# Three attention units and two mixture-of-experts layers over a batch

A Trainium2 kernel in raw Bass, and a series of changes to it. Each change is traced through the code, then its result is given.

Each batch entry runs three attention units of sixteen heads, in four quads of four, and two expert layers whose gated outputs are added into `acc`. `plans()` lays the steps out as lists, where `spread` interleaves extra steps by cost, and every engine walks the same list: a first pass, a looped middle pass and a last pass. The tensor engine writes PSUM in `work_bank`, `pair_bank` and `sum_bank`; the scalar engine does the exponentials, the GELUs and the copies into `head_sums`; the vector engine does the reductions, the gating and the adds into `acc`. `Pass` numbers the steps and hands out banks and slots, and waits on counts of `work_full`, `pair_full`, `probs_ready`, `values_done`, `scalar_done` and `vector_done` order the engines.

## The inputs

The reference program's inputs, by name, type and shape:

~~~text
L0_attn_x: float32 [4, 512, 128]
L0_attn_w_qkv: float32 [128, 384]
L0_attn_w_out: float32 [128, 128]
L0_attn_b_out: float32 [128]
L0_ffn_ln1_g: float32 [128]
L0_ffn_ln1_b: float32 [128]
L0_ffn_ln2_g: float32 [128]
L0_ffn_ln2_b: float32 [128]
L0_ffn_Wq: float32 [128, 128]
L0_ffn_bq: float32 [128]
L0_ffn_Wk: float32 [128, 128]
L0_ffn_bk: float32 [128]
L0_ffn_Wv: float32 [128, 128]
L0_ffn_bv: float32 [128]
L0_ffn_Wo: float32 [128, 128]
L0_ffn_bo: float32 [128]
L0_ffn_Wr: float32 [128, 8]
L0_ffn_br: float32 [8]
L0_ffn_e_w1: float32 [8, 128, 512]
L0_ffn_e_b1: float32 [8, 512]
L0_ffn_e_w2: float32 [8, 512, 128]
L0_ffn_e_b2: float32 [8, 128]
L1_attn_W_query: float32 [16, 128, 8]
L1_attn_W_key: float32 [16, 128, 8]
L1_attn_W_val: float32 [16, 128, 8]
L1_attn_W_out: float32 [16, 8, 128]
L1_ffn_router_w: float32 [128, 8]
L1_ffn_w_in: float32 [8, 128, 128]
L1_ffn_b_in: float32 [8, 128]
L1_ffn_w_out: float32 [8, 128, 128]
L1_ffn_b_out: float32 [8, 128]
~~~

## The kernel

This version passes the check below. Parts that the changes do not touch are left out, as marked.

~~~python
from contextlib import ExitStack
import concourse.bass as bass
from concourse import mybir
F32 = mybir.dt.float32
BF16 = mybir.dt.bfloat16
ALU = mybir.AluOpType
ACT = mybir.ActivationFunctionType
AX_X = mybir.AxisListType.X
P = 128
TILES = 4
HEADS, HD = 16, 8
QUADS, QH = 4, 4
EXPERTS = 8
EPS = 1e-5
SCALE = float(HD) ** -0.5
PARTS = 3
MAX_ROW = 96
SUM_COL = 8
MASKED = -1e30
PER = 2048
CAUSAL = (True, True, False)
COL_G1, COL_B1, COL_G2, COL_B2, COL_BQ, COL_BK, COL_EB1 = range(7)
COL_BIN = COL_EB1 + 4 * EXPERTS
N_COLS = COL_BIN + EXPERTS
ROW_BOUT, ROW_BO, ROW_BV, ROW_BR = 0, P, 2 * P, 3 * P
N_ROW = 3 * P + EXPERTS
SLOT = {(1, 0): 0, (1, 1): 1, (0, 0): 2, (0, 1): 0, (2, 0): 1, (2, 1): 2}
COST = {"max": 3, "expert_in": 17, "expert_out": 17, "scores": 5, "values": 9, "project": 9, "turn": 5,
        "heads_turn": 4, "heads_back": 4, "out_project": 9, "route": 2, "route_turn": 4, "route_bias": 9}
def spread(main, extra):
    out, done, total, n = [], 0, sum(COST.get(step[0][0], 0) for step in main), 0
    for step in main:
        while n < len(extra) and done * len(extra) >= total * (n + 0.5):
            out.append(extra[n])
            n += 1
        out.append(step)
        done += COST.get(step[0][0], 0)
    return out + extra[n:]
def now(*steps):
    return [(step, False) for step in steps]
def ahead(*steps):
    return [(step, True) for step in steps]
def maxima(u, g, of=now):
    return of(*(("max", u, g, i, k) for i in range(TILES) for k in range(len(max_chunks(u, i)))))
def window(u, g, of, before=None, early=(), extra=(), late=()):
    steps = []
    for j in range(TILES):
        for k in range(len(score_pairs(u, j))):
            steps += of(("scores", u, g, j, k))
            if k == 0 and j == 0 and before:
                steps += before
            if k == 0 and j:
                steps += of(("values", u, g, j - 1))
            if k == 0 and j == 1:
                steps += early
    return spread(steps, list(extra)) + list(late)
def plans():
    def rest(u, g, of):
        return of(("values", u, g, TILES - 1))
    def turn(u, g, of=now):
        return of(("max_turn", u, g))
    def heads(u, g, of=now):
        return of(("heads_turn", u, g))
    p = []
    p += ahead(("load",))
    p += window(1, 0, now, extra=maxima(1, 2),
                late=ahead(("stats", "x"), ("norm", "x")))
    p += window(1, 1, now, rest(1, 0, now), early=turn(1, 2) + heads(1, 0), extra=maxima(1, 3),
                late=ahead(("turn", "x"), ("project", 0, 0), ("project", 0, 1), ("project", 0, 2), ("parts", 0),
                           ("stack", 0, 0), ("stack", 0, 1)))
    p += window(1, 2, now, rest(1, 1, now), early=turn(1, 3) + heads(1, 1))
    p += window(1, 3, now, rest(1, 2, now), early=heads(1, 2), extra=maxima(0, 0, ahead), late=turn(0, 0, ahead))
    p += rest(1, 3, now) + maxima(0, 1, ahead)[:5] + heads(1, 3)
    p += maxima(0, 1, ahead)[5:] + now(("heads_back", 1)) + turn(0, 1, ahead)
    p += window(0, 0, ahead, early=now(("out_project", 1), ("stats", "a"), ("norm", "a")),
                extra=maxima(0, 2, ahead))
    p += ahead(("bias", 0), ("bias", 1))
    p += window(0, 1, ahead, rest(0, 0, ahead),
                early=now(("turn", "a")) + heads(0, 0, ahead), extra=maxima(0, 3, ahead)[:5] + now(("route", 0)),
                late=rest(0, 1, ahead) + turn(0, 2, ahead))
    mixture = []
    for e in range(EXPERTS + 1):
        if e < EXPERTS:
            mixture += now(("expert_in", 0, e, 0), ("expert_in", 0, e, 1))
        if e == 1:
            mixture += now(("route_turn", 0), ("route_bias", 0))
        if e:
            mixture += now(("expert_out", 0, e - 1, 0), ("expert_out", 0, e - 1, 1))
    p += spread(mixture, heads(0, 1, ahead) + maxima(0, 3, ahead)[5:] + turn(0, 3, ahead)
                + ahead(("stats", "h"), ("norm", "h")))
    p += now(("stats", "y"), ("norm", "y"))
    p += ahead(("turn", "h"), ("project", 1, 0), ("project", 1, 1), ("project", 1, 2), ("parts", 1))
    p += window(0, 2, ahead, early=now(("turn", "y")),
                late=now(("project", 2, 0), ("project", 2, 1), ("project", 2, 2), ("parts", 2), ("stack", 2, 0),
                         ("stack", 2, 1), ("route", 1)))
    p += window(0, 3, ahead, rest(0, 2, ahead), early=heads(0, 2, ahead), late=rest(0, 3, ahead))
    p += ahead(("stack", 1, 0))
    experts = now(("expert_in", 1, 0, 0), ("expert_in", 1, 0, 1)) + heads(0, 3, ahead)
    experts += now(("route_turn", 1)) + ahead(("heads_back", 0)) + now(("route_bias", 1)) + ahead(("out_project", 0))
    experts += now(("expert_in", 1, 1, 0), ("expert_in", 1, 1, 1), *(("expert_out", 1, 0, k) for k in range(4)))
    experts += now(*(("expert_out", 1, 1, k) for k in range(4)))
    p += spread(experts, maxima(2, 0) + turn(2, 0) + maxima(2, 1))
    p += window(2, 0, now, early=turn(2, 1), extra=maxima(2, 2))
    p += window(2, 1, now, rest(2, 0, now), early=turn(2, 2) + heads(2, 0), extra=maxima(2, 3),
                late=ahead(("stack", 1, 1)))
    p += window(2, 2, now, rest(2, 1, now), early=turn(2, 3) + heads(2, 1), extra=maxima(1, 0, ahead))
    p += window(2, 3, now, rest(2, 2, now), early=turn(1, 0, ahead) + heads(2, 2), extra=maxima(1, 1, ahead),
                late=rest(2, 3, now))
    p += heads(2, 3) + turn(1, 1, ahead) + now(("heads_back", 2), ("out_project", 2), ("store",))
    return ([step for step, is_ahead in p if is_ahead], [step for step, _ in p],
            [step for step, is_ahead in p if not is_ahead])
def score_pairs(u, j):
    width = P * (TILES - j) if CAUSAL[u] else P * TILES
    per_bank = {P: 4, 2 * P: 2}.get(width, 1)
    heads = min(QH, 2 * per_bank)
    return [(list(range(c, c + heads)), width, per_bank) for c in range(0, QH, heads)]
def max_chunks(u, i):
    keys = P * (i + 1) if CAUSAL[u] else P * TILES
    per_bank = {P: 4, 2 * P: 2}.get(keys, 1)
    return [(list(range(c, c + per_bank)), keys) for c in range(0, QH, per_bank)]
class Signal:
    def __init__(self, nc, ctx, name, step=1, first=PER, each=PER):
        self.sem = ctx.enter_context(nc.semaphore(name))
        self.step, self.n, self.first, self.each = step, 0, first, each
    def count(self):
        self.n += self.step
        return self.n
class Counts:
    def __init__(self, eng, name, signals):
        self.eng, self.k = eng, 0
        self.kinds = sorted({(sig.first, sig.each) for sig in signals})
        self.registers = [eng.alloc_register(f"{name}_count{i}") for i in range(6)]
    def begin(self, number, owned):
        self.base = {(first, each): first * min(number, 1) + each * max(number - 1, 0) for first, each in self.kinds}
        self.number, self.looped = number + 1, False
        for sig in owned:
            sig.n = 0
    def begin_looped(self, b, owned):
        self.base = {(first, each): self.eng.snap(b * each + first) for first, each in self.kinds}
        self.number, self.looped = self.eng.snap(b + 2), True
        for sig in owned:
            sig.n = 0
    def at(self, sig, n):
        base = self.base[sig.first, sig.each]
        if not self.looped:
            return base + n
        register = self.registers[self.k % len(self.registers)]
        self.k += 1
        self.eng.reg_add(register, base, n)
        return register
class Pass:
    def __init__(self, plan):
        self.plan = plan
        self.place = {step: n for n, step in enumerate(plan)}
        assert len(self.place) == len(plan)
        works = {kind: 1 for kind in ("turn", "project", "max", "max_turn", "heads_turn", "heads_back",
                                      "out_project", "route", "route_turn", "route_bias")}
        self.work, self.pair = {}, {}
        self.slot, self.slot_before = {}, {}
        self.sum, self.sum_before = {}, {}
        self.done = {}
        self.act, self.pool = {}, {}
        self.dve = {}
        self.work_freed, self.sum_freed = {}, {}
        self.stack_before = {}
        self.landed = {}
        n_act = n_pool = 0
        for step in plan:
            if step[0] == "heads_turn":
                assert self.before(("values", *step[1:], TILES - 1), step), step
            if step[0] == "max_turn":
                assert self.before(("max", *step[1:], TILES - 1, 0), step), step
            if step[0] == "scores" and not self.before(("max_turn", *step[1:3]), step):
                assert step[1] == 1 and step[2] < 2, step
        free_slots, free_sums, last = [(n, None) for n in range(3)], [(n, None) for n in range(2)], {}
        fills = {}
        self.max_quads = [step[1:] for step in plan if step[0] == "max_turn"]
        self.head_quads = [step[1:] for step in plan if step[0] == "heads_turn"]
        self.projects = [step[1] for step in plan if step[0] == "parts"]
        for step in plan:
            kind = step[0]
            if kind in works:
                self.work[step] = len(self.work)
            if kind in ("scores", "expert_in"):
                self.pair[step] = len(self.pair)
                if step[-1] == 0:
                    self.slot[step[:-1]], self.slot_before[step[:-1]] = free_slots.pop(0)
            if kind in ("values", "expert_out"):
                self.done[step] = len(self.done) + 1
                sum_id = self.sum_id(step)
                if sum_id not in self.sum:
                    self.sum[sum_id], self.sum_before[sum_id] = free_sums.pop(0)
                if kind == "values" and step[3] == TILES - 1 or kind == "expert_out" and (step[1] or step[3]):
                    free_sums.append((self.sum[sum_id], sum_id))
                if kind == "values":
                    free_slots.append((self.slot["scores", *step[1:]], step))
                elif step[3] == (1, TILES - 1)[step[1]]:
                    free_slots.append((self.slot["expert_in", step[1], step[2]], step))
            if kind == "scores":
                last[SLOT[step[1], step[2] // 2]] = step
            if kind == "stack":
                slot = SLOT[step[1:]]
                self.stack_before[step] = last.get(slot)
                fills[slot] = fills.get(slot, 0) + 1
                self.landed[step] = fills[slot]
            if kind == "project" and step[2] < 2 or kind == "route" or kind == "values" and step[3] == TILES - 1:
                n_act += 1
                self.act[step] = n_act
# ... lines 209 to 212 left out
    def sum_id(step):
        return step[:3] if step[0] == "values" or step[1] == 0 else step
    def before(self, a, b):
        return a in self.place and self.place[a] < self.place[b]
def build(nc, x, proj, w_expert_in, w_expert_out, w_in, w_out, routers, cols, row, expert_bias, out):
    BATCH = x.shape[0]
    first_pass, middle_pass, last_pass = (Pass(plan) for plan in plans())
    ctx = ExitStack()
    with ctx:
        def sb(name, shape, dt=F32):
            return ctx.enter_context(nc.sbuf_tensor(name, shape, dt))
        signals = []
        def signal(name, counts_in=None, step=1):
            first, each = (counts_in(first_pass), counts_in(middle_pass)) if counts_in else (PER, PER)
            signals.append(Signal(nc, ctx, name, step, first, each))
            return signals[-1]
# ... lines 229 to 254 left out
        part = [sb(f"part{u}", [P, 2, PARTS, TILES * P], BF16) for u in range(3)]
        rest = sb("rest", [P, 2, TILES * P])
        probs = sb("probs", [P, 3, QH, TILES * P])
        head_sums = sb("head_sums", [P, 2, TILES * P])
        heads = sb("heads", [P, TILES, P])
        inv_sum = sb("inv_sum", [P, TILES, QH])
        headsT = sb("headsT", [P, TILES * P])
# ... lines 262 to 278 left out
        psum = ctx.enter_context(nc.psum_tensor("psum", [P, 8, 512], F32))
# ... lines 280 to 282 left out
        loaded = ctx.enter_context(nc.semaphore("loaded"))
        experts_loaded = ctx.enter_context(nc.semaphore("experts_loaded"))
        made = ctx.enter_context(nc.semaphore("made"))
        cleared = ctx.enter_context(nc.semaphore("cleared"))
        arrived = {e: ctx.enter_context(nc.semaphore(f"arrived_{e}")) for e in ("pe", "act", "dve", "pool", "sp")}
        passed = {e: ctx.enter_context(nc.semaphore(f"passed_{e}")) for e in arrived}
# ... lines 289 to 295 left out
        def fills(slot):
            return lambda ps: 16 * PARTS * PARTS * sum(SLOT[step[1:]] == slot for step in ps.landed)
# ... lines 298 to 303 left out
        N_LOADS, N_EXPERT_LOADS = 5, 4
        N_MADE, N_CLEARED = 9, 10
        STACK_DMAS = PARTS * PARTS
        block = ctx.enter_context(nc.Block())
        @block.vector
        def _(eng):
# ... lines 310 to 329 left out
            def run(ps, b):
                def bank(step):
                    eng.wait_ge(work_full.sem, at(work_full, ps.work[step] + 1))
                    return work_bank[ps.work[step] % 2]
                for step in ps.plan:
# ... lines 335 to 379 left out
                    elif kind == "project" and step[2] < 2:
# ... lines 381 to 398 left out
                        else:
                            eng.tensor_tensor(rest[:, k, :], src, part[u][:, k, 0, :], ALU.subtract).then_inc(vector_done.sem, 1)
                            n = vector_done.count()
                        ps.work_freed[ps.work[step]] = n
                        ps.dve[step] = n
                    elif kind == "project":
                        u = step[1]
                        if ps.before(("values", u, QUADS - 1, TILES - 1), step):
                            eng.wait_ge(values_done.sem, at(values_done, ps.done["values", u, QUADS - 1, TILES - 1]))
                        v = bank(step).rearrange("p (t h c) -> p t h c", t=TILES, h=HEADS)
                        if u == 1:
# ... lines 410 to 427 left out
                    elif kind == "max":
# ... lines 429 to 432 left out
                        eng.tensor_reduce(neg_max[:, q % 2, hs[0]:hs[0] + len(hs), i], src, AX_X,
                                          ALU.max, negate=True).then_inc(vector_done.sem, 1)
                        n = vector_done.count()
                        ps.work_freed[ps.work[step]] = n
                        if i == TILES - 1 and k == len(max_chunks(u, i)) - 1:
# ... lines 438 to 440 left out
                            if q >= 2:
                                eng.wait_ge(work_full.sem, at(work_full, ps.work["max_turn", *ps.max_quads[q - 2]] + 1))
                            eng.tensor_copy(parts[:, 0, :], m).then_inc(vector_done.sem, 1)
                            eng.wait_ge(vector_done.sem, at(vector_done, vector_done.count()))
# ... lines 445 to 450 left out
                    elif kind == "max_turn":
# ... lines 452 to 459 left out
                        ps.dve[step] = n
                    elif kind == "heads_turn":
                        _, u, g = step
                        src = bank(step).rearrange("p (t h c) -> p t h c", t=TILES, h=QH)
                        eng.wait_ge(vector_done.sem, at(vector_done, vector_done.n))
                        eng.reciprocal(inv_sum[:, :, :], src[:, :, :, SUM_COL]).then_inc(vector_done.sem, 1)
                        eng.wait_ge(vector_done.sem, at(vector_done, vector_done.count()))
                        dst = heads[:, :, g * QH * HD:(g + 1) * QH * HD].rearrange("p t (h c) -> p t h c", h=QH)
                        inv = inv_sum[:, :, :].unsqueeze(3).to_broadcast([P, TILES, QH, HD])
                        eng.tensor_tensor(dst, src[:, :, :, 0:HD], inv, ALU.mult).then_inc(vector_done.sem, 1)
# ... lines 470 to 477 left out
                    elif kind == "out_project":
                        u = step[1]
                        dst = (x_bias, a_sum, acc)[u]
                        if ps.before(("bias", u), step):
                            eng.wait_ge(gpsimd_done.sem, at(gpsimd_done, ps.pool["bias", u]))
                        elif u == 2:
# ... lines 484 to 488 left out
                        ps.dve[step] = n
                    elif kind == "route":
                        layer = step[1]
                        src = bank(step)[:, 0:TILES * EXPERTS].rearrange("p (t e) -> p t e", t=TILES)
                        def wide(t):
                            return t[:, :].unsqueeze(2).to_broadcast([P, TILES, EXPERTS])
                        if layer == 0:
                            br = rows[:, ROW_BR:ROW_BR + EXPERTS]
                            for t in range(TILES):
# ... lines 498 to 503 left out
                        eng.wait_ge(vector_done.sem, at(vector_done, n))
                        eng.tensor_reduce(gate_s[:, :], logit[:, :, :], AX_X, ALU.max).then_inc(vector_done.sem, 1)
                        eng.wait_ge(vector_done.sem, at(vector_done, vector_done.count()))
                        eng.tensor_tensor(gate_a[:, :, :], logit[:, :, :], wide(gate_s), ALU.subtract).then_inc(vector_done.sem, 1)
                        n = vector_done.count()
                        ps.dve["logit", layer] = n
                        if layer == 0:
                            for t in range(TILES):
                                eng.max(top8[:, t, :], logit[:, t, :]).then_inc(vector_done.sem, 1)
                                n = vector_done.count()
                            eng.wait_ge(vector_done.sem, at(vector_done, n))
# ... lines 515 to 517 left out
                            eng.wait_ge(vector_done.sem, at(vector_done, vector_done.count()))
                            eng.wait_ge(scalar_done.sem, at(scalar_done, ps.act["route", 0]))
                            eng.tensor_tensor(gate_b[:, :, :], gate_b[:, :, :], gate_c[:, :, :], ALU.mult).then_inc(vector_done.sem, 1)
                            eng.wait_ge(vector_done.sem, at(vector_done, vector_done.count()))
# ... lines 522 to 527 left out
                        else:
                            eng.wait_ge(scalar_done.sem, at(scalar_done, ps.act["route", 1]))
                            eng.tensor_reduce(gate_s[:, :], gate_b[:, :, :], AX_X, ALU.add).then_inc(vector_done.sem, 1)
                            eng.wait_ge(vector_done.sem, at(vector_done, vector_done.count()))
# ... lines 532 to 536 left out
                            left = logit
                            for turn, picked in enumerate((gate_a, gate_b)):
                                eng.tensor_reduce(gate_s[:, :], left[:, :, :], AX_X, ALU.max).then_inc(vector_done.sem, 1)
                                eng.wait_ge(vector_done.sem, at(vector_done, vector_done.count()))
                                eng.tensor_tensor(gate_c[:, :, :], left[:, :, :], wide(gate_s), ALU.is_ge).then_inc(vector_done.sem, 1)
                                eng.wait_ge(vector_done.sem, at(vector_done, vector_done.count()))
                                eng.tensor_tensor(gate_c[:, :, :], gate_c[:, :, :], rank[:, :, :], ALU.mult).then_inc(vector_done.sem, 1)
                                eng.wait_ge(vector_done.sem, at(vector_done, vector_done.count()))
                                eng.tensor_reduce(gate_t[:, :], gate_c[:, :, :], AX_X, ALU.max).then_inc(vector_done.sem, 1)
                                eng.wait_ge(vector_done.sem, at(vector_done, vector_done.count()))
                                eng.tensor_tensor(picked[:, :, :], gate_c[:, :, :], wide(gate_t),
                                                             ALU.is_equal).then_inc(vector_done.sem, 1)
                                eng.wait_ge(vector_done.sem, at(vector_done, vector_done.count()))
                                if turn == 0:
                                    eng.scalar_tensor_tensor(out=top8[:, :, :], in0=picked[:, :, :],
                                                                        scalar=-2.0, in1=logit[:, :, :],
                                                                        op0=ALU.mult, op1=ALU.add).then_inc(vector_done.sem, 1)
                                    eng.wait_ge(vector_done.sem, at(vector_done, vector_done.count()))
                                    left = top8
                            eng.tensor_tensor(gate_a[:, :, :], gate_a[:, :, :], gate_b[:, :, :], ALU.add).then_inc(vector_done.sem, 1)
                            eng.wait_ge(vector_done.sem, at(vector_done, vector_done.count()))
                            eng.tensor_tensor(gate[:, :, :], gate_a[:, :, :], logit[:, :, :], ALU.mult).then_inc(vector_done.sem, 1)
                            n = vector_done.count()
                        ps.dve[step] = n
                    elif kind == "route_turn":
                        eng.tensor_copy(gateT[:, :], bank(step)[0:EXPERTS, :]).then_inc(vector_done.sem, 1)
                        n = vector_done.count()
                        ps.work_freed[ps.work[step]] = n
                        ps.dve[step] = n
                    elif kind == "route_bias":
                        eng.wait_ge(vector_done.sem, at(vector_done, ps.dve["residual"] if step[1] == 0 else ps.dve["norm", "y"]))
                        flat = acc[:, :, :].rearrange("p t c -> p (t c)")
                        eng.tensor_tensor(flat, bank(step), flat, ALU.add).then_inc(vector_done.sem, 1)
                        n = vector_done.count()
                        ps.work_freed[ps.work[step]] = n
                        ps.dve[step] = n
                    elif kind == "expert_out":
                        _, layer, e, k = step
                        if layer == 0 and k == 0:
                            continue
                        expert = e if layer == 0 else 4 * e + k
                        eng.wait_ge(values_done.sem, at(values_done, ps.done[step]))
                        src = sum_bank[ps.sum[ps.sum_id(step)]]
                        eng.wait_ge(vector_done.sem, at(vector_done, vector_done.n))
                        for t in range(TILES):
                            eng.scalar_tensor_tensor(
                                out=acc[:, t, :], in0=src[:, t * P:(t + 1) * P],
                                scalar=gate[:, t, expert:expert + 1], in1=acc[:, t, :],
                                op0=ALU.mult, op1=ALU.add).then_inc(vector_done.sem, 1)
                            n = vector_done.count()
                        ps.sum_freed[ps.sum_id(step)] = n
                        ps.dve[step] = n
                eng.wait_ge(vector_done.sem, at(vector_done, vector_done.n))
                eng.sem_inc(vector_done.sem, PER - vector_done.n)
                eng.sem_inc(arrived["dve"], 1)
                eng.wait_ge(arrived["pe"], counts.number)
                eng.sem_inc(passed["dve"], 1)
                eng.wait_ge(arrived["act"], counts.number)
                eng.sem_inc(passed["dve"], 1)
                eng.wait_ge(arrived["pool"], counts.number)
                eng.sem_inc(passed["dve"], 1)
                eng.wait_ge(arrived["sp"], counts.number)
                eng.sem_inc(passed["dve"], 1)
            counts.begin(0, owned)
            run(first_pass, 0)
            with eng.Fori(0, BATCH - 1) as b:
                counts.begin_looped(b, owned)
                run(middle_pass, b)
            counts.begin(BATCH, owned)
            run(last_pass, BATCH - 1)
        @block.scalar
        def _(eng):
            eng.wait_ge(loaded, 16 * N_LOADS)
            counts = Counts(eng, "act", signals)
            at = counts.at
            owned = (scalar_done, probs_ready)
            def run(ps, b):
                for step in ps.plan:
                    kind = step[0]
                    if kind == "project" and step[2] < 2:
                        _, u, k = step
                        eng.wait_ge(vector_done.sem, at(vector_done, ps.dve[step]))
                        eng.activation(part[u][:, k, 1, :], rest[:, k, :], ACT.Copy).then_inc(scalar_done.sem, 1)
                        assert scalar_done.count() == ps.act[step]
                    elif kind == "scores":
                        _, u, g, j, k = step
                        hs, width, per_bank = score_pairs(u, j)[k]
                        n = ps.pair[step]
                        reader = ps.slot_before[step[:-1]]
                        if k == 0 and reader:
                            eng.wait_ge(values_done.sem, at(values_done, ps.done[reader]))
                        eng.wait_ge(pair_full.sem, at(pair_full, n + 1))
# ... lines 629 to 634 left out
                        eng.activation(dst, src, ACT.Exp, scale=SCALE).then_inc(probs_ready.sem, 1)
                        assert probs_ready.count() == n + 1
                    elif kind == "values" and step[3] == TILES - 1:
                        _, u, g, j = step
                        eng.wait_ge(values_done.sem, at(values_done, ps.done[step]))
                        q = ps.head_quads.index((u, g))
                        if q >= 2:
                            eng.wait_ge(work_full.sem, at(work_full, ps.work["heads_turn", *ps.head_quads[q - 2]] + 1))
                        eng.activation(head_sums[:, q % 2, :], sum_bank[ps.sum[ps.sum_id(step)]],
                                       ACT.Copy).then_inc(scalar_done.sem, 1)
                        assert scalar_done.count() == ps.act[step]
                    elif kind == "route":
                        eng.wait_ge(vector_done.sem, at(vector_done, ps.dve["logit", step[1]]))
                        eng.activation(gate_b[:, :, :], gate_a[:, :, :], ACT.Exp).then_inc(scalar_done.sem, 1)
                        assert scalar_done.count() == ps.act[step]
                    elif kind == "expert_in":
                        _, layer, e, k = step
                        n = ps.pair[step]
                        reader = ps.slot_before[step[:-1]]
                        if k == 0 and reader:
                            eng.wait_ge(values_done.sem, at(values_done, ps.done[reader]))
                        eng.wait_ge(pair_full.sem, at(pair_full, n + 1))
                        for f in range(2):
                            c = (COL_BIN if layer else COL_EB1) + 4 * e + 2 * k + f
                            ins = eng.activation(probs[:, ps.slot[step[:-1]], 2 * k + f, :], pair_bank[n % 2][:, f, :],
                                                 ACT.Gelu_apprx_tanh if layer else ACT.Gelu, bias=col[:, c:c + 1])
                        ins.then_inc(probs_ready.sem, 1)
                        assert probs_ready.count() == n + 1
                eng.wait_ge(scalar_done.sem, at(scalar_done, scalar_done.n))
                eng.sem_inc(scalar_done.sem, PER - scalar_done.n)
# ... lines 665 to 683 left out
        def _(eng):
# ... lines 685 to 690 left out
            def run(ps, b):
                def bank(step):
                    n = ps.work[step]
                    if n >= 2:
                        eng.wait_ge(vector_done.sem, at(vector_done, ps.work_freed[n - 2]))
                    return work_bank[n % 2]
                def pair(step):
                    n = ps.pair[step]
                    if n >= 2:
                        eng.wait_ge(probs_ready.sem, at(probs_ready, n - 1))
                    return pair_bank[n % 2]
                for step in ps.plan:
                    kind = step[0]
                    if kind == "turn":
                        src = hn if step[1] in ("h", "a") else xn
                        eng.wait_ge(vector_done.sem, at(vector_done, ps.dve["norm", step[1]]))
# ... lines 707 to 711 left out
                    elif kind == "project":
                        _, u, k = step
                        src = hT if u == 1 else xT
                        eng.wait_ge(vector_done.sem, at(vector_done, ps.dve["turn", ("x", "h", "y")[u]]))
                        dst = bank(step)
                        if k < 2:
# ... lines 718 to 790 left out
                    elif kind == "heads_turn":
                        _, u, g = step
                        eng.wait_ge(scalar_done.sem, at(scalar_done, ps.act["values", u, g, TILES - 1]))
                        q = ps.head_quads.index((u, g))
                        dst = bank(step)
# ... lines 796 to 800 left out
                    elif kind == "heads_back":
                        eng.wait_ge(vector_done.sem, at(vector_done, ps.dve["heads_turn", step[1], QUADS - 1]))
                        dst = bank(step)
                        for t in range(TILES):
# ... lines 805 to 815 left out
                    elif kind == "route":
                        src = hT if step[1] == 0 else xT
                        eng.wait_ge(vector_done.sem, at(vector_done, ps.dve["turn", "a" if step[1] == 0 else "y"]))
                        dst = bank(step)
                        for t in range(TILES):
# ... lines 821 to 824 left out
                    elif kind == "route_turn":
                        eng.wait_ge(vector_done.sem, at(vector_done, ps.dve["route", step[1]]))
                        dst = bank(step)
                        for t in range(TILES):
# ... lines 829 to 849 left out
                    elif kind == "expert_out":
# ... lines 851 to 858 left out
                        if k == 0:
                            eng.wait_ge(probs_ready.sem, at(probs_ready, ps.pair["expert_in", layer, e, 1] + 1))
                        dst = sum_bank[ps.sum[sum_id]]
                        middle = probs[:, ps.slot["expert_in", layer, e]]
# ... lines 863 to 1053 left out
def kernel(**inputs):
# ... lines 1055 to 1058 left out
    D = a["L0_attn_x"].shape[2]
    def by_channel(w):
        return w.reshape(*w.shape[:-1], 2, HEADS // 2, HD).swapaxes(-1, -2).reshape(w.shape)
    def of_heads(w):
        return w.transpose(1, 0, 2).reshape(D, D)
# ... lines 1064 to 1087 left out
    args = [nc.dram_tensor(name, value.shape, F32, kind="ExternalInput").ap() for name, value in arrays.items()]
    out = nc.dram_tensor("out", arrays["x"].shape, F32, kind="ExternalOutput").ap()
# ... lines 1090 to 1093 left out
~~~

## The check

Each version is built for the chip and then run in the instruction-level simulator with its race detector on. The run must end, and the outputs must be finite and agree with the reference within bounds. A version can fail by a data race (a PSUM bank conflict among them), a semaphore race, a deadlock, NaN or inf, wrong values, a read of memory that it has not written, or a refusal by the build. The simulator fills memory that was never written with NaN and refuses most reads of bytes that still belong to an earlier tile.

## Change 1, to the kernel above

~~~diff
--- before.py
+++ after.py
@@ -572,13 +572,13 @@
                         ps.dve[step] = n
                     elif kind == "expert_out":
                         _, layer, e, k = step
-                        if layer == 0 and k == 0:
-                            continue
+                        if layer and k == 0 and e == 0 or not layer and e == 0 and k == 0:
+                            eng.wait_ge(vector_done.sem, at(vector_done, ps.dve["route_bias", layer]))
                         expert = e if layer == 0 else 4 * e + k
                         eng.wait_ge(values_done.sem, at(values_done, ps.done[step]))
                         src = sum_bank[ps.sum[ps.sum_id(step)]]
                         eng.wait_ge(vector_done.sem, at(vector_done, vector_done.n))
-                        for t in range(TILES):
+                        for t in range(TILES) if layer else range(2 * k, 2 * k + 2):
                             eng.scalar_tensor_tensor(
                                 out=acc[:, t, :], in0=src[:, t * P:(t + 1) * P],
                                 scalar=gate[:, t, expert:expert + 1], in1=acc[:, t, :],
~~~

For layer 0, the vector engine's `expert_out` step no longer skips `k == 0` but accumulates two tiles of `acc` per `k`, and each layer's first such step waits for `route_bias`. Two things are to be checked: whether no vector read of `sum_bank` for one `k` overlaps a matmul write to that bank, and whether `values_done` at each `k` covers the two tiles then read.

`sum_id` returns `step[:3]` when `step[1] == 0`, so k = 0 and k = 1 of a layer-0 expert share one entry of `ps.sum`, and both matmul steps write `dst = sum_bank[ps.sum[sum_id]]`. `self.done[step] = len(self.done) + 1` gives them successive counts, n and n + 1. At k = 0 the vector engine now waits for n and reads tiles 0 and 1 there. The version it starts from met `continue` at k = 0 before any `vector_done.count()`, so the unchanged matmul side has no such count to wait for before k = 1. `ps.sum_freed` ends with the k = 1 value, whose own read waits for n + 1.

For the second place, each k waits for its own `ps.done[step]`. That count stands behind the matmuls of step k and says nothing of step k + 1.

So the k = 0 read and the k = 1 writes share a bank on all 128 partitions, unordered. The Trainium skill, "PSUM — Partial Sum Buffer", calls this a collision on the chip even at disjoint columns.

Verdict: it fails with a data race.

Result: the version failed with a data race.

~~~text
PsumBankConflict: PSUM bank conflict (core 0): DVE READ(psum) and the earlier PE WRITE(psum) both use PSUM bank 6, partitions 0-31, and nothing orders them: the earlier instruction is PE instruction #991 and engine DVE is only synchronized with PE instructions through #981. Two engines may not access one 2048-byte PSUM bank within the same 32-partition quadrant at the same time, reads included and whether or not their bytes overlap (here partitions 0-127 on PE and 0-127 on DVE): the bank is one single-ported RAM per partition and the hardware does not arbitrate. On trn2 the NEFF runs to completion and NRT reports TRAINIUM_NC_ERROR_TYPE_PSUM_COLLISION (NRT_EXEC_COMPLETED_WITH_ERR, code 1004), a colliding read can return corrupted data and a colliding Activation or DVE write is mostly dropped; measured for every pairing of a PE write, an Activation read or write and a DVE read or write in one block, clean across quadrants and across banks. Order the two with a semaphore wait, or put them on different banks. (neuron-cc's scheduler fences such pairs, in a pass concourse does not run; Tile serializes the accesses to each PSUM bank.)
[cut]
~~~

## Change 2, to the kernel above

~~~diff
--- before.py
+++ after.py
@@ -65,19 +65,19 @@
     p += ahead(("load",))
     p += window(1, 0, now, extra=maxima(1, 2),
                 late=ahead(("stats", "x"), ("norm", "x")))
-    p += window(1, 1, now, rest(1, 0, now), early=turn(1, 2) + heads(1, 0), extra=maxima(1, 3),
+    p += window(1, 1, now, rest(1, 0, now), early=turn(1, 2), extra=maxima(1, 3) + heads(1, 0),
                 late=ahead(("turn", "x"), ("project", 0, 0), ("project", 0, 1), ("project", 0, 2), ("parts", 0),
                            ("stack", 0, 0), ("stack", 0, 1)))
-    p += window(1, 2, now, rest(1, 1, now), early=turn(1, 3) + heads(1, 1))
-    p += window(1, 3, now, rest(1, 2, now), early=heads(1, 2), extra=maxima(0, 0, ahead), late=turn(0, 0, ahead))
+    p += window(1, 2, now, rest(1, 1, now), early=turn(1, 3), extra=heads(1, 1))
+    p += window(1, 3, now, rest(1, 2, now), extra=heads(1, 2) + maxima(0, 0, ahead), late=turn(0, 0, ahead))
     p += rest(1, 3, now) + maxima(0, 1, ahead)[:5] + heads(1, 3)
     p += maxima(0, 1, ahead)[5:] + now(("heads_back", 1)) + turn(0, 1, ahead)
     p += window(0, 0, ahead, early=now(("out_project", 1), ("stats", "a"), ("norm", "a")),
                 extra=maxima(0, 2, ahead))
     p += ahead(("bias", 0), ("bias", 1))
     p += window(0, 1, ahead, rest(0, 0, ahead),
-                early=now(("turn", "a")) + heads(0, 0, ahead), extra=maxima(0, 3, ahead)[:5] + now(("route", 0)),
-                late=rest(0, 1, ahead) + turn(0, 2, ahead))
+                early=now(("turn", "a")), extra=maxima(0, 3, ahead)[:5] + now(("route", 0)),
+                late=rest(0, 1, ahead) + turn(0, 2, ahead) + heads(0, 0, ahead))
     mixture = []
     for e in range(EXPERTS + 1):
         if e < EXPERTS:
@@ -93,7 +93,7 @@
     p += window(0, 2, ahead, early=now(("turn", "y")),
                 late=now(("project", 2, 0), ("project", 2, 1), ("project", 2, 2), ("parts", 2), ("stack", 2, 0),
                          ("stack", 2, 1), ("route", 1)))
-    p += window(0, 3, ahead, rest(0, 2, ahead), early=heads(0, 2, ahead), late=rest(0, 3, ahead))
+    p += window(0, 3, ahead, rest(0, 2, ahead), extra=heads(0, 2, ahead), late=rest(0, 3, ahead))
     p += ahead(("stack", 1, 0))
     experts = now(("expert_in", 1, 0, 0), ("expert_in", 1, 0, 1)) + heads(0, 3, ahead)
     experts += now(("route_turn", 1)) + ahead(("heads_back", 0)) + now(("route_bias", 1)) + ahead(("out_project", 0))
@@ -101,10 +101,10 @@
     experts += now(*(("expert_out", 1, 1, k) for k in range(4)))
     p += spread(experts, maxima(2, 0) + turn(2, 0) + maxima(2, 1))
     p += window(2, 0, now, early=turn(2, 1), extra=maxima(2, 2))
-    p += window(2, 1, now, rest(2, 0, now), early=turn(2, 2) + heads(2, 0), extra=maxima(2, 3),
+    p += window(2, 1, now, rest(2, 0, now), early=turn(2, 2), extra=maxima(2, 3) + heads(2, 0),
                 late=ahead(("stack", 1, 1)))
-    p += window(2, 2, now, rest(2, 1, now), early=turn(2, 3) + heads(2, 1), extra=maxima(1, 0, ahead))
-    p += window(2, 3, now, rest(2, 2, now), early=turn(1, 0, ahead) + heads(2, 2), extra=maxima(1, 1, ahead),
+    p += window(2, 2, now, rest(2, 1, now), early=turn(2, 3), extra=maxima(1, 0, ahead) + heads(2, 1))
+    p += window(2, 3, now, rest(2, 2, now), early=turn(1, 0, ahead), extra=maxima(1, 1, ahead) + heads(2, 2),
                 late=rest(2, 3, now))
     p += heads(2, 3) + turn(1, 1, ahead) + now(("heads_back", 2), ("out_project", 2), ("store",))
     return ([step for step, is_ahead in p if is_ahead], [step for step, _ in p],
@@ -165,13 +165,6 @@
         self.stack_before = {}
         self.landed = {}
         n_act = n_pool = 0
-        for step in plan:
-            if step[0] == "heads_turn":
-                assert self.before(("values", *step[1:], TILES - 1), step), step
-            if step[0] == "max_turn":
-                assert self.before(("max", *step[1:], TILES - 1, 0), step), step
-            if step[0] == "scores" and not self.before(("max_turn", *step[1:3]), step):
-                assert step[1] == 1 and step[2] < 2, step
         free_slots, free_sums, last = [(n, None) for n in range(3)], [(n, None) for n in range(2)], {}
         fills = {}
         self.max_quads = [step[1:] for step in plan if step[0] == "max_turn"]
~~~

Several `heads_turn` steps move from `early` to `extra` or `late` in the windows of all three units, and the ordering assertions in `Pass` are removed. Two things are to be checked: whether `spread` places every `heads_turn` after the final `values` step whose `scalar_done` count it awaits, and whether each half of `head_sums` is read by its `heads_turn` before `scalar` refills it.

`window(1, 3, ...)` has six `scores` steps at cost 5 and, with `rest(1, 2, now)`, four `values` steps at cost 9, so `total` is 66. Its `extra` is `heads(1, 2) + maxima(0, 0, ahead)`, 1 + 11 = 12 entries. `spread` releases entry 0 when `done * 12` reaches 66 * 0.5 = 33. After the first `scores`, `done` is 5 and 60 suffices, so `heads_turn` of (1, 2) lands before `("values", 1, 2, 3)`. The assertion on this order is gone, so the build goes on.

For `head_sums`, quad 2's refill (q = 2) waits for quad 0's `heads_turn`. That one closes the spread part of `window(1, 1, ...)`: entry 11 needs 759, and 57 * 12 = 684 before the last step. This half is safe.

In the middle pass the tensor engine stops at that `heads_turn` for `scalar_done` count 5; only two `values` copies and two `project` copies came earlier. The scalar engine's fifth needs `values_done` 12. Eleven `values` steps are done, and the twelfth stands behind the tensor engine's own wait. Neither moves.

Verdict: it deadlocks.

Result: the version deadlocked.

~~~text
DeadlockException: Deadlock detected!
simulate(): machine quiescent with 6 timeline(s) still parked — deadlock:
  Core 0: PE waits for ACT, ACT waits for PE.
  The program has branches, so an instruction said to be still to come may never run.
  Core 0: PE is stuck at I-4057 (RegisterAlu, just before kernel.py:790): scalar_done (Sem119) is 2052 and must be >= 2053. ACT I-2304 (Activation, kernel.py:636) adds 1 on each pass of its loop, and ACT is stuck in that loop at I-2368; 33 more instructions would add to it.
  Core 0: ACT is stuck at I-2368 (RegisterAlu, just before kernel.py:636): values_done (Sem116) is 2059 and must be >= 2060. PE I-3724 (Matmult, kernel.py:778) adds 1 on each pass of its loop, and PE is stuck in that loop at I-4057; 129 more instructions would add to it.
[cut]
~~~

## Change 3, to the kernel above

This one passes the check and is taken as given; a later change starts from it.

~~~diff
--- before.py
+++ after.py
@@ -165,13 +165,6 @@
         self.stack_before = {}
         self.landed = {}
         n_act = n_pool = 0
-        for step in plan:
-            if step[0] == "heads_turn":
-                assert self.before(("values", *step[1:], TILES - 1), step), step
-            if step[0] == "max_turn":
-                assert self.before(("max", *step[1:], TILES - 1, 0), step), step
-            if step[0] == "scores" and not self.before(("max_turn", *step[1:3]), step):
-                assert step[1] == 1 and step[2] < 2, step
         free_slots, free_sums, last = [(n, None) for n in range(3)], [(n, None) for n in range(2)], {}
         fills = {}
         self.max_quads = [step[1:] for step in plan if step[0] == "max_turn"]
~~~

## Change 4, to the kernel above

~~~diff
--- before.py
+++ after.py
@@ -101,10 +101,10 @@
     experts += now(*(("expert_out", 1, 1, k) for k in range(4)))
     p += spread(experts, maxima(2, 0) + turn(2, 0) + maxima(2, 1))
     p += window(2, 0, now, early=turn(2, 1), extra=maxima(2, 2))
-    p += window(2, 1, now, rest(2, 0, now), early=turn(2, 2) + heads(2, 0), extra=maxima(2, 3),
+    p += window(2, 1, now, rest(2, 0, now), early=turn(2, 2), extra=maxima(2, 3) + heads(2, 0),
                 late=ahead(("stack", 1, 1)))
-    p += window(2, 2, now, rest(2, 1, now), early=turn(2, 3) + heads(2, 1), extra=maxima(1, 0, ahead))
-    p += window(2, 3, now, rest(2, 2, now), early=turn(1, 0, ahead) + heads(2, 2), extra=maxima(1, 1, ahead),
+    p += window(2, 2, now, rest(2, 1, now), early=turn(2, 3), extra=maxima(1, 0, ahead) + heads(2, 1))
+    p += window(2, 3, now, rest(2, 2, now), early=turn(1, 0, ahead), extra=maxima(1, 1, ahead) + heads(2, 2),
                 late=rest(2, 3, now))
     p += heads(2, 3) + turn(1, 1, ahead) + now(("heads_back", 2), ("out_project", 2), ("store",))
     return ([step for step, is_ahead in p if is_ahead], [step for step, _ in p],
~~~

In the unit-2 windows, `heads_turn` for quads 0, 1 and 2 moves from `early` to the end of `extra`, behind the maxima, and the assertions in `Pass` stay. Two things are to be checked: whether `spread` puts each moved `heads_turn` after its quad's last `values` step, and whether each half of `head_sums` is refilled only after the `heads_turn` two quads earlier has read it.

Unit 2 is not causal, so each window has eight `scores` steps at cost 5 and, with `rest`, four `values` steps at cost 9: `total` is 76, and 71 is done before the last `scores`. In `window(2, 1, ...)` the `heads_turn` is entry 16 of 17 and needs `done * 17` at 76 * 16.5 = 1254; 71 * 17 is 1207. In the next two windows it is entry 11 of 12 and needs 874; 71 * 12 is 852. All three are appended by `out + extra[n:]`. Each moved quad's last `values` is the window's `before`, right after its first `scores`, so every moved `heads_turn` follows it and the assertions hold.

The `heads_turn` order is the same, so each `q` is too. The scalar engine refills half `q % 2` after `work_full` counts the `heads_turn` at q - 2. Quad 2 refills inside `window(2, 3, ...)`, after quad 0's `heads_turn` closed the spread part of `window(2, 1, ...)`. Quad 3 refills in `late`, after quad 1's closed `window(2, 2, ...)`. Both awaited steps stand earlier in the common plan, so no half is overwritten unread and no wait points forward.

Verdict: it passes the check.

Result: the version passed the check.

## Change 5, on top of change 3

~~~diff
--- before.py
+++ after.py
@@ -65,19 +65,19 @@
     p += ahead(("load",))
     p += window(1, 0, now, extra=maxima(1, 2),
                 late=ahead(("stats", "x"), ("norm", "x")))
-    p += window(1, 1, now, rest(1, 0, now), early=turn(1, 2) + heads(1, 0), extra=maxima(1, 3),
+    p += window(1, 1, now, rest(1, 0, now), early=turn(1, 2), extra=maxima(1, 3) + heads(1, 0),
                 late=ahead(("turn", "x"), ("project", 0, 0), ("project", 0, 1), ("project", 0, 2), ("parts", 0),
                            ("stack", 0, 0), ("stack", 0, 1)))
-    p += window(1, 2, now, rest(1, 1, now), early=turn(1, 3) + heads(1, 1))
-    p += window(1, 3, now, rest(1, 2, now), early=heads(1, 2), extra=maxima(0, 0, ahead), late=turn(0, 0, ahead))
+    p += window(1, 2, now, rest(1, 1, now), early=turn(1, 3), extra=heads(1, 1))
+    p += window(1, 3, now, rest(1, 2, now), extra=heads(1, 2) + maxima(0, 0, ahead), late=turn(0, 0, ahead))
     p += rest(1, 3, now) + maxima(0, 1, ahead)[:5] + heads(1, 3)
     p += maxima(0, 1, ahead)[5:] + now(("heads_back", 1)) + turn(0, 1, ahead)
     p += window(0, 0, ahead, early=now(("out_project", 1), ("stats", "a"), ("norm", "a")),
                 extra=maxima(0, 2, ahead))
     p += ahead(("bias", 0), ("bias", 1))
     p += window(0, 1, ahead, rest(0, 0, ahead),
-                early=now(("turn", "a")) + heads(0, 0, ahead), extra=maxima(0, 3, ahead)[:5] + now(("route", 0)),
-                late=rest(0, 1, ahead) + turn(0, 2, ahead))
+                early=now(("turn", "a")), extra=maxima(0, 3, ahead)[:5] + now(("route", 0)),
+                late=rest(0, 1, ahead) + turn(0, 2, ahead) + heads(0, 0, ahead))
     mixture = []
     for e in range(EXPERTS + 1):
         if e < EXPERTS:
@@ -93,7 +93,7 @@
     p += window(0, 2, ahead, early=now(("turn", "y")),
                 late=now(("project", 2, 0), ("project", 2, 1), ("project", 2, 2), ("parts", 2), ("stack", 2, 0),
                          ("stack", 2, 1), ("route", 1)))
-    p += window(0, 3, ahead, rest(0, 2, ahead), early=heads(0, 2, ahead), late=rest(0, 3, ahead))
+    p += window(0, 3, ahead, rest(0, 2, ahead), extra=heads(0, 2, ahead), late=rest(0, 3, ahead))
     p += ahead(("stack", 1, 0))
     experts = now(("expert_in", 1, 0, 0), ("expert_in", 1, 0, 1)) + heads(0, 3, ahead)
     experts += now(("route_turn", 1)) + ahead(("heads_back", 0)) + now(("route_bias", 1)) + ahead(("out_project", 0))
@@ -101,10 +101,10 @@
     experts += now(*(("expert_out", 1, 1, k) for k in range(4)))
     p += spread(experts, maxima(2, 0) + turn(2, 0) + maxima(2, 1))
     p += window(2, 0, now, early=turn(2, 1), extra=maxima(2, 2))
-    p += window(2, 1, now, rest(2, 0, now), early=turn(2, 2) + heads(2, 0), extra=maxima(2, 3),
+    p += window(2, 1, now, rest(2, 0, now), early=turn(2, 2), extra=maxima(2, 3) + heads(2, 0),
                 late=ahead(("stack", 1, 1)))
-    p += window(2, 2, now, rest(2, 1, now), early=turn(2, 3) + heads(2, 1), extra=maxima(1, 0, ahead))
-    p += window(2, 3, now, rest(2, 2, now), early=turn(1, 0, ahead) + heads(2, 2), extra=maxima(1, 1, ahead),
+    p += window(2, 2, now, rest(2, 1, now), early=turn(2, 3), extra=maxima(1, 0, ahead) + heads(2, 1))
+    p += window(2, 3, now, rest(2, 2, now), early=turn(1, 0, ahead), extra=maxima(1, 1, ahead) + heads(2, 2),
                 late=rest(2, 3, now))
     p += heads(2, 3) + turn(1, 1, ahead) + now(("heads_back", 2), ("out_project", 2), ("store",))
     return ([step for step, is_ahead in p if is_ahead], [step for step, _ in p],
@@ -565,13 +565,13 @@
                         ps.dve[step] = n
                     elif kind == "expert_out":
                         _, layer, e, k = step
-                        if layer == 0 and k == 0:
-                            continue
+                        if layer and k == 0 and e == 0 or not layer and e == 0 and k == 0:
+                            eng.wait_ge(vector_done.sem, at(vector_done, ps.dve["route_bias", layer]))
                         expert = e if layer == 0 else 4 * e + k
                         eng.wait_ge(values_done.sem, at(values_done, ps.done[step]))
                         src = sum_bank[ps.sum[ps.sum_id(step)]]
                         eng.wait_ge(vector_done.sem, at(vector_done, vector_done.n))
-                        for t in range(TILES):
+                        for t in range(TILES) if layer else range(2 * k, 2 * k + 2):
                             eng.scalar_tensor_tensor(
                                 out=acc[:, t, :], in0=src[:, t * P:(t + 1) * P],
                                 scalar=gate[:, t, expert:expert + 1], in1=acc[:, t, :],
~~~

Several `heads_turn` steps move from `early` to `extra` or `late`, and layer 0's vector `expert_out` accumulates two tiles per `k`, with an added `route_bias` wait. Two things are to be checked: whether every `heads_turn` follows the last `values` step whose `scalar_done` count it awaits, and whether vector reads of `sum_bank` for one `k` never overlap matmul writes to that bank.

`window(1, 3, ...)` costs six `scores` at 5 and four `values` at 9, `total` 66. Its `extra` starts with `heads(1, 2)` and has 12 entries, so `spread` releases that step once `done * 12` reaches 33. One `scores` gives 60, and the next main step is `rest(1, 2, now)`. The `heads_turn` thus precedes `("values", 1, 2, 3)`, and the version it starts from has no assertion on that order.

At the second place, `sum_id` gives both layer-0 k of an expert one bank. The vector engine now reads at k = 0 after that step's count, unordered against k = 1's matmul writes: a second fault. Every `expert_out` is a `now` step, absent from the first pass, and in the middle plan stands behind `window(1, 3, ...)`, so it is never reached.

There the tensor engine waits at `heads_turn` for `scalar_done` count 5, with 4 given by two `project` and two `values` copies. The scalar engine's fifth waits for `values_done` 12, with 11 given. The twelfth lies behind the tensor engine's wait, which closes the circle.

Verdict: it deadlocks.

Result: the version deadlocked.

~~~text
DeadlockException: Deadlock detected!
simulate(): machine quiescent with 6 timeline(s) still parked — deadlock:
  Core 0: PE waits for ACT, ACT waits for PE.
  The program has branches, so an instruction said to be still to come may never run.
  Core 0: PE is stuck at I-4111 (RegisterAlu, just before kernel.py:790): scalar_done (Sem119) is 2052 and must be >= 2053. ACT I-2358 (Activation, kernel.py:636) adds 1 on each pass of its loop, and ACT is stuck in that loop at I-2422; 33 more instructions would add to it.
  Core 0: ACT is stuck at I-2422 (RegisterAlu, just before kernel.py:636): values_done (Sem116) is 2059 and must be >= 2060. PE I-3778 (Matmult, kernel.py:778) adds 1 on each pass of its loop, and PE is stuck in that loop at I-4111; 129 more instructions would add to it.
[cut]
~~~
